# A change to a kernel

A Trainium2 kernel in raw Bass. Each change is traced through the code before it is run; then its result is given, and at the end why.

## The inputs

The reference program's inputs, by name, type and shape:

~~~text
L0_attn_x: float32 [2, 1024, 128]
L0_attn_W_Q: float32 [128, 128]
L0_attn_W_KV: float32 [128, 256]
L0_attn_W1: float32 [128, 128]
L0_attn_b1: float32 [128]
L0_attn_W2: float32 [128, 128]
L0_attn_b2: float32 [128]
L0_ffn_n1_w: float32 [128]
L0_ffn_n2_w: float32 [128]
L0_ffn_wq: float32 [128, 128]
L0_ffn_wk: float32 [128, 128]
L0_ffn_wv: float32 [128, 128]
L0_ffn_wo: float32 [128, 128]
L0_ffn_qn_w: float32 [8]
L0_ffn_kn_w: float32 [8]
L0_ffn_gate_w: float32 [4, 128]
L0_ffn_e0_up: float32 [256, 128]
L0_ffn_e0_down: float32 [128, 256]
L0_ffn_e1_w1: float32 [256, 128]
L0_ffn_e1_w2: float32 [256, 128]
L0_ffn_e1_down: float32 [128, 256]
L0_ffn_e2_l1: float32 [256, 128]
L0_ffn_e2_l2: float32 [256, 256]
L0_ffn_e2_l3: float32 [256, 256]
L0_ffn_e2_l4: float32 [128, 256]
L0_ffn_e3_down: float32 [128, 128]
L0_ffn_e3_up: float32 [256, 128]
L0_ffn_e3_out: float32 [128, 256]
L1_attn_W_K: float32 [16, 64, 128]
L1_attn_W_Q: float32 [16, 64, 128]
L1_attn_W_V: float32 [16, 64, 128]
L1_attn_W_O: float32 [128, 1024]
L1_ffn_Wg: float32 [128, 8]
L1_ffn_W11: float32 [8, 128, 256]
L1_ffn_W12: float32 [8, 128, 256]
L1_ffn_W2: float32 [8, 256, 128]
~~~

## The kernel

This version passes the check below. Parts that the changes do not touch are left out, as marked.

~~~python
from contextlib import ExitStack
import numpy as np
import concourse.bass as bass
from concourse import mybir
F32 = mybir.dt.float32
F32R = mybir.dt.float32r
I32 = mybir.dt.int32
U32 = mybir.dt.uint32
ALU = mybir.AluOpType
ACT = mybir.ActivationFunctionType
AX = mybir.AxisListType
P = 128
B, S, D = 2, 1024, 128
NT = B * S // P
TB = S // P
NC = B * S // 512
LN_EPS = 1e-5
RMS_EPS = 1.1920929e-07
MASKED = -1e30
LR = 1e-3
CS = 64
CHUNKS = S // CS
SWEEPS = 5
CONVERGED = 2.0 ** -11
H0, HD0 = 16, 8
HG = 4
QM = 24
M_ZERO = 32
# ... lines 29 to 31 left out
SLOTS = TILES1 * P
# ... lines 33 to 41 left out
def offsets(parts):
    at, out = 0, {}
    for name, n in parts:
        out[name] = (at, at + n)
        at += n
    return out, at
# ... lines 48 to 50 left out
    def __init__(self, sem, names):
        self.sem, self.names = sem, list(names)
        self.per_trip = len(self.names)
        self.index = {n: i + 1 for i, n in enumerate(self.names)}
    def at(self, name, trip, back=0):
        return trip * self.per_trip + (self.index[name] + self.per_trip * (1 - back))
def program(nc, x_in, w0_in, w1_in, out):
    with ExitStack() as ctx:
        def sb(name, shape, dt=F32):
            return ctx.enter_context(nc.sbuf_tensor(name, shape, dt))
        def sem(name):
            return ctx.enter_context(nc.semaphore(name))
        PS = ctx.enter_context(nc.psum_tensor("PS", [P, 8, 512], F32))
        by_expert = nc.dram_tensor("by_expert", (SLOTS, D), F32).ap()
        expert_out = nc.dram_tensor("expert_out", (SLOTS, D), F32).ap()
        X = sb("X", [P, NT, D])
        XT = sb("XT", [P, B * S + CS])
        ident = sb("ident", [P, P])
# ... lines 69 to 81 left out
        HI = pe_[:, :, :, :].rearrange("p h m n -> p (h m n)").rearrange("p (t n) -> p t n", t=NT)
        ZT = pe_[:, 2:4, :, :]
        QZ, SZ = (pe_[:, 2 * a:2 * a + 2, :, :].rearrange("p h m n -> p (h m) n") for a in range(2))
# ... lines 85 to 99 left out
        with nc.sbuf_tensor("qta", [P, HG, S], F32R) as qta, nc.sbuf_tensor("qtb", [P, HG, S], F32R) as qtb:
# ... lines 101 to 104 left out
        with ExitStack() as early:
            def sb0(name, shape, dt=F32):
                return early.enter_context(nc.sbuf_tensor(name, shape, dt))
# ... lines 108 to 122 left out
            STN = 3 * P + 2 * P + 2
# ... lines 124 to 134 left out
            XN = sb0("XN", [P, NT, D])
# ... lines 136 to 140 left out
        def area(n):
            taken[0] += n
            assert taken[0] <= 14336, taken
            return arena[:, taken[0] - n:taken[0]]
        QKV = area(NT * 3 * D).rearrange("p (t n) -> p t n", t=NT)
        LO = area(NT * 2 * D).rearrange("p (t n) -> p t n", t=NT)
# ... lines 147 to 154 left out
        def head_parts(name):
            return sb(name, [P, B * 2 * S], F32R).rearrange("p (b h n) -> p b h n", b=B, h=2)
        QA, KA, KB = (head_parts(n) for n in ("QA", "KA", "KB"))
        RAW = sb("RAW", [P, 2, S])
        VS = sb("VS", [P, B, TB, P])
        WOZ = sb("WOZ", [P, H1, D])
        NPROB = 3
        PN = sb("PN", [P, NPROB, S])
        PTB = sb("PTB", [P, 8 * 512])
        Z1 = sb("Z1", [P, 2, 512])
        mask_row = sb("mask_row", [P, S])
        NM = sb("NM", [P, 2 * TB])
        SM = sb("SM", [P, 2, 2 * TB])
        RS = sb("RS", [P, 2 * TB])
        XM = sb("XM", [P, NT, D])
        HB = sb("HB", [P, 4, 2 * P])
        YS = sb("YS", [P, 4 * D])
# ... lines 172 to 177 left out
        XGT, TH = scr[:, 0:512], scr[:, 512:1024].rearrange("p (j n) -> p j n", j=2)
        GV = wqkv_n[:, 0:2 * P]
        lo_ = W1_AT["wo"][0]
        XGS = W1[:, lo_:lo_ + 1024].rearrange("p (m c n) -> p m c n", m=2, c=4)
        lo_ = W1_AT["w11"][0]
        WST = W1[:, lo_:lo_ + 8 * 3 * HID].rearrange("p (j n) -> p j n", j=8)
        YG = [XM, W1[:, lo_:lo_ + NT * D].rearrange("p (t d) -> p t d", t=NT)]
        def w0(name, lo=0, hi=None):
            a, b = W0_AT[name]
            return W0[:, a + lo:(b if hi is None else a + hi)]
        def w1(name, lo=0, hi=None):
            a, b = W1_AT[name]
            return W1[:, a + lo:(b if hi is None else a + hi)]
# ... lines 191 to 194 left out
        N_CONST = 1
# ... lines 196 to 209 left out
            def pe(self, chunk, name, sweep=None):
                if name in self.pe0:
                    return chunk * self.tm + (2 + self.pe0.index(name))
                if name in self.pes:
                    return chunk * self.tm + sweep * len(self.pes) + (2 + len(self.pe0) + self.pes.index(name))
                return (chunk + 1) * self.tm + 1
            def dv(self, chunk, name, sweep=None):
                if name in self.dv0:
                    return chunk * self.td + (2 + self.dv0.index(name))
                if name in self.dvs:
                    return chunk * self.td + sweep * len(self.dvs) + (2 + len(self.dv0) + self.dvs.index(name))
                return chunk * self.td + (2 + len(self.dv0) + self.sweeps * len(self.dvs) + self.dv1.index(name))
            def dv_before(self, chunk, sweep):
                return chunk * self.td + sweep * len(self.dvs) + (1 + len(self.dv0))
            def ac(self, chunk, sweep=None):
                return chunk * self.ta + (2 if sweep is None else sweep + 3)
# ... lines 226 to 229 left out
        SWEEP_B = [(c, j) for c in range(2) for j in range(4 * c + 4)]
        NB = len(SWEEP_B)
        LAST = [3, NB - 1]
        TRIPS = B * H0 // HG
# ... lines 234 to 238 left out
        TURN_BANK = 7
        def turned(kind, half):
            return [(kind, half)] + [("copy", kind, half, h) for h in range(HG)]
# ... lines 242 to 250 left out
        for n in range(NB + 1):
            if n < NB:
                SECOND0 += [("st", n, h) for h in range(HG)]
            if n >= 1:
                SECOND0 += [("pv", n - 1)]
# ... lines 256 to 258 left out
        def train(q):
            steps = [("t", q, "base")]
            for k in range(SWEEPS):
                steps += [("t", q, "zc", k)]
                steps += [("t", q, "kvn")] if k + 1 == SWEEPS else []
                steps += [("t", q, "y", k), ("t", q, "ds", k), ("t", q, "dc", k)]
            return steps + [("t", q, "up")]
        def merge(turns, **streams):
            left = {name: list(items) for name, items in streams.items()}
            order = [left[name].pop(0) for name in turns]
            assert not any(left.values())
            return order
        SLOT = merge(("stsftssffstsffftststsfffstffsftfffffsftfstfsstsftfstfstsffsstfstfstfttsfstssftffftffffftff"
                 "tstsssfftssssstffstfstfststfsftsfstfsfstfstfsfstfftsfsstsstfsftffttfsftssfftsssfftfsftsf"), t=train(1) + train(0), f=FIRST0, s=SECOND0)
        SLOT_HEAD = merge(("fttftffffffftfffffffftfffftffftfftffftffffffffffffftfftfftfftffftfftfftfftffttfftfftfftfff"
                 "fft"), t=train(0), f=FIRST0)
        SLOT_TAIL = merge(("ssttssstsstsssstssssstssssstsstsststsssststststssstssssstststsssstssssstssssstssststs"), t=train(1), s=SECOND0)
        for half, last in ((0, ("st", 3, HG - 1)), (1, ("st", NB - 1, HG - 1))):
            assert SLOT.index(("tq2", half)) > SLOT.index(last)
        def is_turn(r):
            return r[0] in ("tk", "tq", "tq2", "to")
# ... lines 280 to 296 left out
        f0_act = Steps(sem("f0_scalar"), [("qa" if r[1] == "tq" else "qb",) + r[2:] for r in FIRST0 if r[0] == "copy"])
        s0_act = Steps(sem("s0_scalar"), [("ex",) + r[1:] for r in SECOND0 if r[0] == "st"])
        f0_dve = Steps(sem("f0_vector"), vector_steps(FIRST0))
        s0_dve = Steps(sem("s0_vector"), vector_steps(SECOND0))
        s0_keys, s0_queries, s0_values = sem("a0_keys_staged"), sem("a0_queries_staged"), sem("a0_values_staged")
        s0_masked = sem("s0_diagonal_masked")
        DIAG0 = [n for n, (c, j) in enumerate(SWEEP_B) if j >= 4 * c]
        UPDATE = ["w1", "b1", "b1c", "w2", "b2", "b2c"]
        tpe, tact, tdve = [], [], []
        for q in range(2):
            tpe += [(q, "base")]
            tdve += [(q, n) for n in ("zbt", "zb", "vbt", "vb")]
            for k in range(SWEEPS):
                last = k + 1 == SWEEPS
                tpe += ([(q, "zc", k)] if k else []) + ([(q, "kvn")] if last else [])
                tpe += [(q, n, k) for n in ("yt", "ym", "ds", "dc")] + [(q, "kk") if last else (q, "ss", k)]
                tact += [(q, "th", k)] + ([(q, "kvn")] if last else [])
                tdve += ([(q, "z", k)] if k else []) + [(q, n, k) for n in ("st", "sm")]
                tdve += [] if k else [(q, "cd"), (q, "cm")]
                tdve += [(q, n, k) for n in ("dyt", "u", "dym", "d", "g3", "dz")] + [(q, "g1") if last else (q, "g2", k)]
                tdve += [] if k else [(q, "cc"), (q, "co")]
            tpe += [(q, "up1"), (q, "up2")]
            tdve += [(q, n) for n in UPDATE]
        t_pe, t_act, t_dve = Steps(sem("ttt_products"), tpe), Steps(sem("ttt_scalar"), tact), \
            Steps(sem("ttt_vector"), tdve)
        t_pool = Steps(sem("ttt_chunk_staged"), [(0, "xc"), (1, "xc")])
        units = []
        def unit(name, blocks, rhs, then, dst):
            units.append((name, blocks, rhs, then, dst))
        HU = {}
        def slot(name):
            HU.setdefault(name, len(HU))
            return HU[name]
        def layer(tag, wname, k_blocks, m_blocks, src, then):
            for m in range(m_blocks):
                blocks = [w0(wname, kb * 128 * m_blocks + m * 128, kb * 128 * m_blocks + m * 128 + 128)
                          for kb in range(k_blocks)]
                rhs = [None] * k_blocks if src is None else [slot((src, kb)) for kb in range(k_blocks)]
                unit((tag, m), blocks, rhs, then, slot((tag, m)) if then != "none" else None)
# ... lines 336 to 353 left out
        DOWN = {0: ("e0_down", "e0h"), 1: ("e1_down", "e1v"), 2: ("e2_l4", "e2c"), 3: ("e3_out", "e3b")}
# ... lines 355 to 366 left out
        def unit_freed(u):
            then = units[u][3]
            return (m0_act, ("u", u)) if then == "gelu" else (m0_dve, ("sg", u) if then == "silu" else ("tm", u))
        def two(name):
            return sem(name + "_0"), sem(name + "_1")
        ROUNDS = B * H1 // 2
        TURNS = [(u, k) for u in range(2 * TB) for k in range((u // 2 + 4) // 4)]
        GROUPS = [range(0, 4), range(4, 6), range(6, 8)]
        GROUP_OF = {i: g for g, tiles_ in enumerate(GROUPS) for i in tiles_}
        PAIRS = range(0, TB, 2)
        S_BANK = [u % 4 if u < 8 else 2 * (u % 2) for u in range(2 * TB)]
        S_AFTER = {0: (14,), 1: (14,), 2: (15,), 3: (15,), 8: (4, 5), 9: (6, 7)}
        S_AFTER.update({u: (u - 4,) for u in range(4, 8)})
        S_AFTER.update({u: (u - 2,) for u in range(10, 16)})
        Z_BANK = 6
        RING = (4, 5, 7)
        def steps1(text):
            steps = []
            for word in text.split():
                name = word.rstrip("'+")
                kind = name.rstrip("0123456789.")
                late = word.count("'") - word.count("+")
                steps.append(((kind,) + tuple(int(n) for n in name[len(kind):].split(".")), late))
            return steps
# ... lines 391 to 400 left out
        MOE_FROM, BATCHES = 4, TILES1 // 4
        ROUTER_STEPS = 2
        MOE = ("mt", "mc", "mu", "mg", "mh", "md", "my")
        ONCE = {"send": range(MOE_FROM - B, MOE_FROM), "cm": (ROUNDS - 1,)}
# ... lines 405 to 456 left out
        counts(PE1, S=scored, T=turned, pv=weighed, w=added, q=staged1, k=staged1, v=staged1,
               mt=tok_turned, mu=up_made, md=down_made)
# ... lines 459 to 472 left out
        def after(e, item, r):
            if r >= (MOE_FROM if item[0] in MOE else 0):
                s, n = done1[item, r]
                e.wait_ge(s, n)
        def after_ring(e, item, r):
            if ring_before[item, r] is not None:
                after(e, *ring_before[item, r])
        def after_all(e, items, r):
            last = {}
            for item in items:
                s, n = done1[item, r]
                last[s.name] = max(last.get(s.name, (0, s))[0], n), s
            for n, s in last.values():
                e.wait_ge(s, n)
        pe_all = pe_[:, :, :, :].rearrange("p h m n -> p (h m n)")
        def half_of(g, r):
            return (ROUNDS_PER * r + g) % 2
        ROUNDS_PER = len(GROUPS)
        def probs(g, r):
            n = 512 if g == 0 else 256
            return (pe_all, PTB[:, :])[half_of(g, r)].rearrange("p (h j n) -> p h j n", h=2, n=n)
        def columns(i):
            return slice((i - GROUPS[GROUP_OF[i]][0]) * P, (i - GROUPS[GROUP_OF[i]][0] + 1) * P)
        def prob_rows(u, r):
            return PN[:, (2 * TB * r + u) % NPROB, 0:(u // 2 + 1) * P]
        def scores_of(u):
            w = (u // 2 + 1) * P
            banks = PS[:, S_BANK[u]:S_BANK[u] + (w + 511) // 512, :]
            return banks.rearrange("p a n -> p (a n)")[:, 0:w]
        def turned_to(u, k, r):
            i, h = u // 2, u % 2
            n = min(4, i + 1 - 4 * k)
            return (probs(GROUP_OF[i], r)[:, h, 4 * k:4 * k + n, columns(i)],
                    PS[:, ring_bank[("T", u, k), r], 0:n * P].rearrange("p (j n) -> p j n", j=n))
        def z_to(g, r):
            n = len(GROUPS[g]) * P
            return Z1[:, half_of(g, r), 0:n], PS[:, Z_BANK, 0:n]
        def raw_to(kind, c, r):
            return RAW[:, ("q", "k").index(kind), 512 * c:512 * (c + 1)], PS[:, ring_bank[(kind, c), r], :]
        def values_to(c, r):
            return (VS[:, r % 2, 4 * c:4 * c + 4, :],
                    PS[:, ring_bank[("v", c), r], :].rearrange("p (t n) -> p t n", t=4))
        def tokens_to(r):
            return XGT, PS[:, ring_bank[("mt", 0), r], :]
        def out_to(r):
            return YS[:, :], PS[:, ring_bank[("md", 0), r], :]
        def batch(r):
            return r - MOE_FROM
        def head_rows(h):
            return slice(h * HD1, (h + 1) * HD1)
# ... lines 523 to 540 left out
        def parity(sweep):
            return (sweep + SWEEPS) % 2
        def chunk_before(q):
            return (0, 0) if q else (1, 1)
        def wait(e, steps, name, trip, back=0):
            e.wait_ge(steps.sem, steps.at(name, trip, back))
        def tiles(ap, t, n=1):
            return ap[:, bass.ds(t, n), :]
# ... lines 549 to 598 left out
        def _(pool):
            count = [0]
            def link(ins):
                count[0] += 1
                ins.then_inc(pool_chain, 1)
                pool.wait_ge(pool_chain, count[0])
# ... lines 605 to 631 left out
            def ttt(run):
                with pool.Fori(0, CHUNKS) as c:
                    pool.wait_ge(run.mm, c * run.tm + 1)
                    src = XT[:, 0:B * S].rearrange("p (b s) -> p b s", b=B)[:, :, bass.ts(c, CS)]
                    pool.tensor_copy(xc[:, :, :], src).then_inc(run.staged, 1)
# ... lines 637 to 642 left out
            def heads(ap, b, g, off):
                v = ap[:, b * TB:(b + 1) * TB, bass.ds(g * (HG * HD0) + off, HG * HD0)]
                return v.rearrange("p t (h e) -> p t h e", h=HG)
            def put(tm, at):
                return tm.rearrange("p t (h n) -> p t h n", h=HG)[:, :, :, at:at + HD0]
            def tokens(q, pair):
                p, back = chunk_before(q)
                wait(pool, t_pe, (p, "kvn"), pair, back)
                at = pair * (2 * CS) + (q + 1) * CS
                for e in range(B):
                    ins = pool.tensor_copy(xc[:, e, :], XT[:, bass.ds(at + e * S, CS)])
                ins.then_inc(t_pool.sem, 1)
            def keys(trip, b, g):
                wait(pool, f0_pe, ("tk", 1), trip, 1)
                pool.tensor_copy(put(tmk, 0), heads(QKV, b, g, D))
                pool.tensor_copy(put(tmk, HD0), heads(LO, b, g, D))
                pool.tensor_copy(put(tmk, 2 * HD0), heads(QKV, b, g, D)).then_inc(s0_keys, 1)
            def queries(b, g):
                tmq = tmqs[:, b, :, :]
                pool.tensor_copy(put(tmq, 0), heads(QKV, b, g, 0))
                pool.tensor_copy(put(tmq, HD0), heads(QKV, b, g, 0))
                pool.tensor_copy(put(tmq, 2 * HD0), heads(LO, b, g, 0))
                pool.memset(tmq.rearrange("p t (h n) -> p t h n", h=HG)[:, :, :, QM:QM + 1], 0.0)\
                    .then_inc(s0_queries, 1)
            def values(trip, b, g):
                wait(pool, s0_pe, ("pv", NB - 1), trip, 1)
                pool.tensor_copy(put(tmv, 0), heads(QKV, b, g, 2 * D)).then_inc(s0_values, 1)
            def diagonals(trip, some):
                for n in some:
                    wait(pool, s0_act, ("ex", n, HG - 1), trip)
                    block = pe_[:, :, n % 2, 0:P]
                    pool.affine_select(out=block, in_=block, compare_op=ALU.is_ge, fill=0.0, base=0,
                                       pattern=[[0, HG], [1, P]], channel_multiplier=-1).then_inc(s0_masked, 1)
            def slot(s, before, b, g, more):
                values(before, b, g)
                tokens(1, before)
                diagonals(before, DIAG0[0:4])
                if more:
                    keys(s + 1, b, g + 1)
                    wait(pool, f0_pe, ("tq2", 1), before)
                    queries(b, g + 1)
                tokens(0, s)
                diagonals(before, DIAG0[4:8])
# ... lines 686 to 715 left out
            def send(b):
                pool.wait_ge(routed, 1)
                pool.wait_ge(slots_cleared, 48)
                for t in range(TB * b, TB * (b + 1)):
                    for k in range(2):
                        pool.indirect_dma_start(
                            by_expert[:, :], bass.IndirectOffsetOnAxis(idx[:, t, k:k + 1], 0), XM[:, t, :], None,
                            bounds_check=SLOTS - 1, oob_is_err=False).then_inc(dispatched, 16)
                pool.wait_ge(dispatched, 32 * TB * (b + 1))
            for item, r in rounds(POOL1):
# ... lines 726 to 758 left out
            for t in range(NT):
                for k in range(2):
                    pool.indirect_dma_start(YG[t // TB][:, 2 * (t % TB) + k, :], None, expert_out[:, :],
                                            bass.IndirectOffsetOnAxis(idx[:, t, k:k + 1], 0),
                                            bounds_check=SLOTS - 1, oob_is_err=False).then_inc(fetched[t], 16)
        @block.scalar
        def _(act):
            act.sem_inc(f0_act.sem, f0_act.per_trip)
            act.sem_inc(s0_act.sem, s0_act.per_trip)
            act.sem_inc(m0_act.sem, m0_act.per_trip)
            act.sem_inc(t_act.sem, t_act.per_trip)
            act.sem_inc(ttt_full.th, 1)
            act.wait_ge(const_ready, N_CONST)
            def norm(layer):
                act.wait_ge(ln_var[layer], NT)
                act.activation(sd[:, :], mv[:, :, 1], ACT.Sqrt, bias=eps[:, 0:1]).then_inc(ln_sd[layer], 1)
                for c in range(NC):
                    act.wait_ge(xt_ps[layer], c + 1)
                    act.copy(XT[:, c * 512:(c + 1) * 512], PS[:, c, :]).then_inc(xt_done[layer], 1)
# ... lines 778 to 792 left out
            def ttt(run):
                with act.Fori(0, CHUNKS) as c:
                    act.wait_ge(run.mm, run.pe(c, "kv"))
                    act.copy(kv[:, :, :], PS[:, 0, :].rearrange("p (a n) -> p a n", a=4)).then_inc(run.th, 1)
                    with act.Fori(0, run.trips) as trip:
                        for par in range(2):
                            sweep = trip * 2 + par
                            act.wait_ge(run.ew, run.dv(c, "z", sweep))
                            act.activation(th[:, :, :], zh[:, :, :], ACT.Tanh).then_inc(run.th, 1)
            act.wait_ge(a0_zero, 1)
            act.wait_ge(first_kv, 1)
            act.copy(kvs[:, 0, :, :], PS[:, 1, :].rearrange("p (a n) -> p a n", a=4)).then_inc(first_copy, 1)
            def slot(order, s, before):
                for r in order:
                    if r[0] == "t" and r[2] == "kvn":
                        q = r[1]
                        wait(act, t_pe, r[1:], before if q else s)
                        act.copy(kvs[:, 1 - q, :, :], PS[:, 1, :].rearrange("p (a n) -> p a n", a=4))\
                            .then_inc(t_act.sem, 1)
                    elif r[0] == "t" and r[2] == "zc":
                        _, q, _, k = r
                        src = zh if k else zb
                        wait(act, t_dve, (q, "z", k) if k else (q, "zb"), before if q else s)
                        act.activation(th[:, :, :], src[:, :, :], ACT.Tanh).then_inc(t_act.sem, 1)
                    elif r[0] == "copy":
                        _, kind, half, h = r
                        dst = qta if kind == "tq" else qtb
                        rows = slice(32 * h, 32 * h + 32)
                        wait(act, f0_pe, (kind, half), s)
                        act.copy(dst[rows, h, 512 * half:512 * (half + 1)], PS[rows, TURN_BANK, :])\
                            .then_inc(f0_act.sem, 1)
                    elif r[0] == "st":
                        _, n, h = r
                        c, j = SWEEP_B[n]
                        w = 512 * (c + 1) - max(512 * c, P * j)
                        wait(act, s0_pe, r, before)
                        if n >= 2:
                            wait(act, s0_pe, ("pv", n - 2), before)
                        act.activation(pe_[:, h, n % 2, 0:w], PS[:, 4 + h % 2, 0:w], ACT.Exp, scale=HD0 ** -0.5)\
# ... lines 832 to 860 left out
            def gate(layer, experts):
                act.wait_ge(gl_sub[layer], 1)
                act.activation(ge[:, :, 0:experts], lg[:, :, 0:experts], ACT.Exp).then_inc(gl_exp[layer], 1)
            gate(0, E0)
            with act.Fori(0, NC) as c:
                for u, (name, _, _, then, dst) in enumerate(units):
# ... lines 867 to 871 left out
                    else:
                        act.activation(e1t[:, name[1], :], PS[:, u % 6, :], ACT.Tanh, scale=0.5)\
                            .then_inc(m0_act.sem, 1)
            norm(1)
# ... lines 876 to 934 left out
        def _(dve):
            count = [0]
            def link(ins):
                count[0] += 1
                ins.then_inc(dve_chain, 1)
                dve.wait_ge(dve_chain, count[0])
# ... lines 941 to 959 left out
            def rms(which):
                squares = LO[:, :, 0:D]
                for t in range(NT):
                    dve.tensor_tensor_reduce(squares[:, t, :], XN[:, t, :], XN[:, t, :], 1.0, 0.0, ALU.mult, ALU.add,
                                             ssq[:, t:t + 1]).then_inc(rms_ss[which], 1)
# ... lines 965 to 994 left out
            def ttt(run):
                n = P // 2
                with dve.Fori(0, CHUNKS) as c:
                    dve.wait_ge(run.th, run.ac(c))
                    dve.tensor_scalar(vb[:, 0, :], kv[:, 2, :], 1.0 / D, ST_B2C, ALU.mult, ALU.subtract)\
                        .then_inc(run.ew, 1)
                    dve.scalar_tensor_tensor(vb[:, 1, :], kv[:, 3, :], 1.0 / D, ST_B2, ALU.mult,
                                             ALU.subtract).then_inc(run.ew, 1)
                    dve.wait_ge(run.mm, run.pe(c, "base"))
                    dve.scalar_tensor_tensor(g1[:, :], PS[:, 1, 0:P], 1.0, lr_mask_h[:, :], ALU.add, ALU.mult)\
                        .then_inc(run.ew, 1)
                    dve.tensor_scalar(zb[:, 0, :], PS[:, 1, P:2 * P], ST_B1C, 0.5, ALU.add, ALU.mult)\
                        .then_inc(run.ew, 1)
                    dve.scalar_tensor_tensor(zb[:, 1, :], PS[:, 1, 2 * P:3 * P], 0.5, ST_B1, ALU.mult, ALU.add)\
                        .then_inc(run.ew, 1)
                    dve.memset(gr[:, 1, :, :], 0.0).then_inc(run.ew, 1)
                    with dve.Fori(0, run.trips) as trip:
                        for par in range(2):
                            sweep = trip * 2 + par
                            dve.wait_ge(run.mm, run.pe(c, "zc", sweep))
                            dve.wait_ge(run.ew, run.dv_before(c, sweep))
                            dve.tensor_tensor(zh[:, :, :], PS[:, 0, 0:2 * P].rearrange("p (a n) -> p a n", a=2),
                                              zb[:, :, :], ALU.add).then_inc(run.ew, 1)
                            dve.wait_ge(run.th, run.ac(c, sweep))
                            dve.scalar_tensor_tensor(sl[:, :, :], th[:, :, :], 1.0, zh[:, :, :], ALU.add, ALU.mult)\
                                .then_inc(run.ew, 1)
                            dve.wait_ge(run.mm, run.pe(c, "ys", sweep))
                            dve.scalar_tensor_tensor(g2[:, :], PS[:, 0, 2 * P:3 * P], 1.0, lr_mask[:, :], ALU.add,
                                                     ALU.mult).then_inc(run.ew, 1)
                            dve.wait_ge(run.ew, run.dv(c, "s", sweep))
                            dve.scalar_tensor_tensor(du[:, :], th[:, 1, :], 1.0, sl[:, 1, :], ALU.subtract,
                                                     ALU.mult).then_inc(run.ew, 1)
                            dve.wait_ge(run.ew, run.dv(c, "u", sweep))
                            dve.scalar_tensor_tensor(dd[:, :], th[:, 1, :], 1.0, du[:, :], ALU.add,
                                                     ALU.subtract).then_inc(run.ew, 1)
                            dve.wait_ge(run.mm, run.pe(c, "yc", sweep))
# ... lines 1031 to 1041 left out
                    dve.wait_ge(run.mm, run.pe(c, "up"))
                    dve.scalar_tensor_tensor(st[:, 0:3 * P], PS[:, 0, 0:3 * P], -LR, st[:, 0:3 * P], ALU.mult,
                                             ALU.add).then_inc(run.ew, 1)
                    dve.scalar_tensor_tensor(ST_B1, PS[:, 0, 3 * P:4 * P], -LR / 2, ST_B1, ALU.mult, ALU.add)\
                        .then_inc(run.ew, 1)
                    dve.scalar_tensor_tensor(ST_B2, PS[:, 1, 0:P], -LR / D, ST_B2, ALU.mult, ALU.add)\
                        .then_inc(run.ew, 1)
                    dve.scalar_tensor_tensor(ST_B1C, PS[:, 1, P:P + 1], -LR, ST_B1C, ALU.mult, ALU.add)\
                        .then_inc(run.ew, 1)
                    dve.scalar_tensor_tensor(ST_B2C, PS[:, 1, P + 1:P + 2], -LR / D, ST_B2C, ALU.mult, ALU.add)\
                        .then_inc(run.ew, 1)
                dve.wait_ge(run.ew, CHUNKS * run.td + 1)
            def train_step(trip, q, name, k=None):
                def on(dep, *a):
                    wait(dve, t_dve, (q, dep) + a, trip)
                def done(ins):
                    ins.then_inc(t_dve.sem, 1)
                gd = None if k is None else gr[:, parity(k), :, :]
                src = zh if k else zb
                if name == "base":
                    wait(dve, t_pe, (q, "base"), trip)
                    p, back = chunk_before(q)
                    wait(dve, t_dve, (p, "b2c"), trip, back)
                    wait(dve, t_act, (p, "kvn"), trip, back)
                    done(dve.tensor_scalar(zb[:, 0, :], PS[:, 0, P:2 * P], ST_B1C, 0.5, ALU.add, ALU.mult))
                    done(dve.scalar_tensor_tensor(zb[:, 1, :], PS[:, 0, 2 * P:3 * P], 0.5, ST_B1, ALU.mult, ALU.add))
                    done(dve.tensor_scalar(vb[:, 0, :], kvs[:, q, 2, :], 1.0 / D, ST_B2C, ALU.mult, ALU.subtract))
                    done(dve.scalar_tensor_tensor(vb[:, 1, :], kvs[:, q, 3, :], 1.0 / D, ST_B2, ALU.mult,
                                                  ALU.subtract))
                elif name == "zc":
                    if k:
                        wait(dve, t_pe, (q, "zc", k), trip)
                        on("sm", k - 1)
                        done(dve.tensor_tensor(zh[:, :, :], PS[:, 0, 0:2 * P].rearrange("p (a n) -> p a n", a=2),
                                               zb[:, :, :], ALU.add))
                    wait(dve, t_act, (q, "th", k), trip)
                    on("z", k) if k else on("zb")
                    for i in range(2):
                        done(dve.scalar_tensor_tensor(sl[:, i, :], th[:, i, :], 1.0, src[:, i, :], ALU.add, ALU.mult))
                    if k == 0:
                        check_difference()
                        on("cd")
                        done(check_maxima())
                elif name == "y":
                    wait(dve, t_pe, (q, "yt", k), trip)
                    if k == 0:
                        on("cm")
                    done(dve.scalar_tensor_tensor(gd[:, 0, :], PS[:, 1, 0:P], 1.0 / D, vb[:, 0, :], ALU.mult,
                                                  ALU.subtract))
                    on("sm", k)
                    done(dve.scalar_tensor_tensor(du[:, :], th[:, 1, :], 1.0, sl[:, 1, :], ALU.subtract, ALU.mult))
                    wait(dve, t_pe, (q, "ym", k), trip)
                    done(dve.scalar_tensor_tensor(gd[:, 1, :], PS[:, 0, 2 * P:3 * P], 1.0 / D, vb[:, 1, :], ALU.mult,
                                                  ALU.subtract))
                    on("u", k)
                    done(dve.scalar_tensor_tensor(dd[:, :], th[:, 1, :], 1.0, du[:, :], ALU.add, ALU.subtract))
                elif name == "ds":
                    wait(dve, t_pe, (q, "ds", k), trip)
                    done(dve.tensor_tensor(g3[:, :], PS[:, 1, 3 * P:4 * P], lr_mask[:, :], ALU.mult))
                elif name == "dc":
                    wait(dve, t_pe, (q, "dc", k), trip)
                    on("d", k)
                    done(dve.scalar_tensor_tensor(gd[:, 2, :], PS[:, 0, 3 * P:4 * P], 0.5, dd[:, :], ALU.mult,
                                                  ALU.mult))
                    if k + 1 < SWEEPS:
                        wait(dve, t_pe, (q, "ss", k), trip)
                        done(dve.scalar_tensor_tensor(g2[:, :], PS[:, 1, 2 * P:3 * P], 1.0, lr_mask[:, :], ALU.add,
                                                      ALU.mult))
                    else:
                        wait(dve, t_pe, (q, "kk"), trip)
                        next_g1().then_inc(t_dve.sem, 1)
                    if k == 0:
                        on("cm")
                        done(check_bounds())
                        on("cc")
                        done(check_keep())
                elif name == "up":
                    for dst, bank, lo, hi, by in ((ST_W1, 0, 0, P, -LR), (ST_B1, 0, P, 2 * P, -LR / 2),
                                                  (ST_B1C, 0, 2 * P, 2 * P + 1, -LR),
                                                  (st[:, P:3 * P], 1, 0, 2 * P, -LR), (ST_B2, 1, 2 * P, 3 * P, -LR / D),
                                                  (ST_B2C, 1, 3 * P, 3 * P + 1, -LR / D)):
                        if lo == 0:
                            wait(dve, t_pe, (q, ("up1", "up2")[bank]), trip)
                        done(dve.scalar_tensor_tensor(dst, PS[:, bank, lo:hi], by, dst, ALU.mult, ALU.add))
            def check_difference(last=False):
                ins = dve.tensor_tensor(grc[:, 6:8, :], gr[:, 1, 1:3, :], gr[:, 0, 1:3, :], ALU.subtract)
                if last:
                    return ins
                ins.then_inc(t_dve.sem, 1)
            def check_maxima():
                return dve.tensor_reduce(cmax[:, :], grc[:, 4:8, :], AX.X, ALU.max, apply_absolute_value=True)
            def check_bounds():
                return dve.scalar_tensor_tensor(cin[:, :], cmax[:, 0:2], CONVERGED, cmax[:, 2:4], ALU.mult, ALU.is_ge)
            def check_keep():
                return dve.tensor_tensor(okay[:, :], okay[:, :], cin[:, :], ALU.min)
            def next_g1():
                return dve.scalar_tensor_tensor(g1[:, :], PS[:, 1, 2 * P:3 * P], 1.0, lr_mask_h[:, :], ALU.add,
                                                ALU.mult)
            link(dve.memset(grc[:, :, :], 0.0))
# ... lines 1141 to 1190 left out
            slot(SLOT_TAIL, TRIPS, TRIPS - 1, 0, TRIPS // 2 - 1)
            dve.wait_ge(t_dve.sem, t_dve.at((1, "b2c"), TRIPS - 1))
            link(check_difference(last=True))
            link(check_maxima())
# ... lines 1195 to 1207 left out
            with dve.If(settled == 0):
                dve.tensor_copy(st[:, :], st0[:, :]).then_inc(ttt_reset, 1)
                dve.wait_ge(ttt_reset, 1)
                ttt(ttt_full)
# ... lines 1212 to 1251 left out
                def rows(v):
                    return v.unsqueeze(2).broadcast_to([P, NT, n])
# ... lines 1254 to 1268 left out
                    def other(k):
                        return p_[:, :, f:f + 1].broadcast_to([P, NT, k])
# ... lines 1271 to 1500 left out
        def _(pe):
# ... lines 1502 to 1504 left out
            pe.wait_ge(const_ready, N_CONST)
            def turn(layer, src, ready, done, first_bank=0):
                for t in range(NT):
                    if ready is not None:
                        pe.wait_ge(ready, t + 1)
                    ins = pe.transpose(PS[:, first_bank + t // 4, (t % 4) * P:(t % 4 + 1) * P], src[:, t, :],
                                       ident[:, :])
                    if t % 4 == 3:
                        ins.then_inc(done, 1)
            turn(0, XN, ln_done[0], xt_ps[0])
            pe.wait_ge(qkv_w, 1)
# ... lines 1516 to 1521 left out
            def mm(*args, **kw):
                return pe.matmul(*args, skip_group_check=True, **kw)
            def ttt(run):
                def ps(bank, k):
                    return PS[:, bank, k * P:(k + 1) * P]
                xcv = xc[:, :, :].rearrange("p b s -> p (b s)")
                with pe.Fori(0, CHUNKS) as c:
# ... lines 1529 to 1534 left out
                    mm(ps(0, 3), xcv, wv, start=True, stop=True).then_inc(run.mm, 1)
                    pe.wait_ge(run.th, run.ac(c))
                    mm(ps(1, 0), kv[:, 0, :], kv[:, 0, :], start=True, stop=True)
                    mm(ps(1, 1), ST_W1, kv[:, 0, :], start=True, stop=True)
                    mm(ps(1, 2), kv[:, 0, :], ST_W1, start=True, stop=True).then_inc(run.mm, 1)
                    with pe.Fori(0, run.trips) as trip:
                        for par in range(2):
                            sweep = trip * 2 + par
                            dyo, dzo = gr[:, 1 - par, 1, :], gr[:, 1 - par, 2, :]
                            dyt = gr[:, par, 0, :]
                            s_t, s_tm = sl[:, 0, :], sl[:, 1, :]
                            pe.wait_ge(run.ew, run.dv_before(c, sweep))
                            mm(ps(0, 0), dzo, g1[:, :], start=True, stop=True)
                            mm(ps(0, 1), g1[:, :], dzo, start=True, stop=True).then_inc(run.mm, 1)
                            pe.wait_ge(run.ew, run.dv(c, "s", sweep))
                            mm(ps(0, 2), s_t, s_t, start=True, stop=True)
                            mm(ps(1, 0), ST_W2, s_t, start=True, stop=False)
                            mm(ps(1, 1), s_t, ST_W2, start=False, stop=False).then_inc(run.mm, 1)
                            pe.wait_ge(run.ew, run.dv(c, "g2", sweep))
                            mm(ps(1, 0), dyo, g2[:, :], start=False, stop=False)
                            mm(ps(1, 1), g2[:, :], dyo, start=False, stop=True).then_inc(run.mm, 1)
                            pe.wait_ge(run.ew, run.dv(c, "dy", sweep))
                            mm(ps(0, 3), dyt, dyt, start=True, stop=True)
                            mm(ps(1, 2), dyt, ST_W2T, start=True, stop=False).then_inc(run.mm, 1)
                            pe.wait_ge(run.ew, run.dv(c, "g3", sweep))
                            mm(ps(1, 2), g3[:, :], s_tm, start=False, stop=True).then_inc(run.mm, 1)
                    pe.wait_ge(run.ew, run.dv_before(c, run.sweeps))
                    dy, dz, s_tm = gr[:, 1, 1, :], gr[:, 1, 2, :], sl[:, 1, :]
                    mm(ps(0, 0), kv[:, 1, :], dz, start=True, stop=True)
                    mm(ps(0, 1), s_tm, dy, start=True, stop=True)
# ... lines 1565 to 1569 left out
            def train_step(trip, q, name, k=None):
                def ps(bank, i):
                    return PS[:, bank, i * P:(i + 1) * P]
                def on(dep, *a):
                    wait(pe, t_dve, (q, dep) + a, trip)
                s_t, s_tm = sl[:, 0, :], sl[:, 1, :]
                p, back = chunk_before(q)
                if name == "base":
                    wait(pe, t_dve, (p, "b1c"), trip, back)
                    wait(pe, t_act, (p, "kvn"), trip, back)
                    mm(ps(0, 1), ST_W1, kvs[:, q, 0, :], start=True, stop=True)
                    mm(ps(0, 2), kvs[:, q, 0, :], ST_W1, start=True, stop=True).then_inc(t_pe.sem, 1)
                elif name == "zc" and k:
                    dzo = gr[:, 1 - parity(k), 2, :]
                    on("dz", k - 1)
                    mm(ps(0, 0), dzo, g1[:, :], start=True, stop=True)
                    mm(ps(0, 1), g1[:, :], dzo, start=True, stop=True).then_inc(t_pe.sem, 1)
                elif name == "kvn":
                    wait(pe, t_pool, (q, "xc"), trip)
                    on("g2", SWEEPS - 2)
                    keys_values().then_inc(t_pe.sem, 1)
                elif name == "y":
                    on("st", k)
                    if k + 1 == SWEEPS:
                        wait(pe, t_act, (q, "kvn"), trip)
                    ins = mm(ps(1, 0), ST_W2, s_t, start=True, stop=not k)
                    if k:
                        dyo = gr[:, 1 - parity(k), 1, :]
                        ins = mm(ps(1, 0), dyo, g2[:, :], start=False, stop=True)
                    ins.then_inc(t_pe.sem, 1)
                    ins = mm(ps(0, 2), s_t, ST_W2, start=True, stop=not k)
                    if k:
                        ins = mm(ps(0, 2), g2[:, :], dyo, start=False, stop=True)
                    ins.then_inc(t_pe.sem, 1)
                elif name == "ds":
                    dyt = gr[:, parity(k), 0, :]
                    on("dyt", k)
                    mm(ps(1, 3), dyt, dyt, start=True, stop=True).then_inc(t_pe.sem, 1)
                    on("dym", k)
                    mm(ps(0, 3), dyt, ST_W2T, start=True, stop=False)
                elif name == "dc":
                    on("g3", k)
                    mm(ps(0, 3), g3[:, :], s_tm, start=False, stop=True).then_inc(t_pe.sem, 1)
                    if k + 1 < SWEEPS:
                        mm(ps(1, 2), s_t, s_t, start=True, stop=True).then_inc(t_pe.sem, 1)
                    else:
                        kt = kvs[:, 1 - q, 0, :]
                        mm(ps(1, 2), kt, kt, start=True, stop=True).then_inc(t_pe.sem, 1)
                elif name == "up":
                    on("dz", SWEEPS - 1)
                    dy, dz = gr[:, 1, 1, :], gr[:, 1, 2, :]
                    mm(ps(0, 0), kvs[:, q, 1, :], dz, start=True, stop=True)
                    mm(ps(0, 1), ones[:, :], dz, start=True, stop=True)
                    mm(PS[:, 0, 2 * P:2 * P + 1], dz, ones[:, 0:1], start=True, stop=True).then_inc(t_pe.sem, 1)
                    on("g1")
                    mm(ps(1, 0), s_tm, dy, start=True, stop=True)
                    mm(ps(1, 1), dy, s_tm, start=True, stop=True)
                    mm(ps(1, 2), ones[:, :], dy, start=True, stop=True)
                    mm(PS[:, 1, 3 * P:3 * P + 1], dy, ones[:, 0:1], start=True, stop=True).then_inc(t_pe.sem, 1)
            def keys_values():
                xcv = xc[:, :, :].rearrange("p b s -> p (b s)")
                wk, wv = w0("wk_ttt"), w0("wv_ttt")
                mm(PS[:, 1, 0:P], wk, xcv, start=True, stop=True)
                mm(PS[:, 1, P:2 * P], xcv, wk, start=True, stop=True)
                mm(PS[:, 1, 2 * P:3 * P], wv, xcv, start=True, stop=True)
                return mm(PS[:, 1, 3 * P:4 * P], xcv, wv, start=True, stop=True)
# ... lines 1636 to 1766 left out
            def gate(layer, weights, experts, bank):
                for t in range(NT):
                    ins = pe.matmul(PS[:, bank, t * experts:(t + 1) * experts], XT[:, t * P:(t + 1) * P], weights,
                                    start=True, stop=True)
                ins.then_inc(gl_ps[layer], 1)
# ... lines 1772 to 1928 left out
def pack(parts, made):
    cols = []
    for name, n in parts:
        a = np.asarray(made[name], np.float32).reshape(P, n)
        cols.append(a)
    return np.ascontiguousarray(np.concatenate(cols, axis=1))
def blocks_of(wt):
    k, n = wt.shape
    return wt.reshape(k // P, P, n).transpose(1, 0, 2).reshape(P, -1)
# ... lines 1938 to 1960 left out
def kernel(**inputs):
    from concourse import bacc
    from concourse.bass_utils import run_bass_kernel_spmd
    x, w0, w1 = layout(inputs)
    nc = bacc.Bacc("TRN2", target_bir_lowering=False, num_devices=1)
    args = [nc.dram_tensor(n, a.shape, F32, kind="ExternalInput").ap()
            for n, a in (("x", x), ("w0", w0), ("w1", w1))]
    out = nc.dram_tensor("out", (B * S, D), F32, kind="ExternalOutput").ap()
    program(nc, *args, out)
    r = run_bass_kernel_spmd(nc, [{"x": x, "w0": w0, "w1": w1}], core_ids=[0])
    return r.results[0]["out"].reshape(B, S, D)
~~~

## The check

Each version is built for the chip and then run in the instruction-level simulator with its race detector on. The run must end, and the outputs must be finite and agree with the reference within bounds. A version can fail by a data race, a semaphore race, a deadlock, NaN or inf, wrong values, a read of memory that it has not written, or a refusal by the build. The simulator fills memory that was never written with NaN and refuses most reads of bytes that still belong to an earlier tile. The race detector takes semaphore waits and drains, with what follows from them, as order. Queue order serves between TensorE's matmuls and transposes, except in the row-tile case below; on another engine it does not order a compute instruction's write after an earlier compute instruction's read, whatever the distance. It also counts as data races, when nothing orders them, two engines on one PSUM bank and 32-partition quadrant, reads included; two matmuls from different row tiles of one tiling mode into one bank and quadrant; and two Pool instructions in which different Q7 cores both read or both write the same 16 partitions, the cores being counted from each operand's start partition. A wait on an engine's compute instruction covers its earlier compute instructions. Most reads of SBUF or PSUM bytes last written under another tensor's name are refused, padding included.

## Change 1, to the kernel above

~~~diff
--- before.py
+++ after.py
@@ -311,7 +311,7 @@
                 tpe += ([(q, "zc", k)] if k else []) + ([(q, "kvn")] if last else [])
                 tpe += [(q, n, k) for n in ("yt", "ym", "ds", "dc")] + [(q, "kk") if last else (q, "ss", k)]
                 tact += [(q, "th", k)] + ([(q, "kvn")] if last else [])
-                tdve += ([(q, "z", k)] if k else []) + [(q, n, k) for n in ("st", "sm")]
+                tdve += [(q, n, k) for n in ("st", "sm")]
                 tdve += [] if k else [(q, "cd"), (q, "cm")]
                 tdve += [(q, n, k) for n in ("dyt", "u", "dym", "d", "g3", "dz")] + [(q, "g1") if last else (q, "g2", k)]
                 tdve += [] if k else [(q, "cc"), (q, "co")]
@@ -811,9 +811,13 @@
                             .then_inc(t_act.sem, 1)
                     elif r[0] == "t" and r[2] == "zc":
                         _, q, _, k = r
-                        src = zh if k else zb
-                        wait(act, t_dve, (q, "z", k) if k else (q, "zb"), before if q else s)
-                        act.activation(th[:, :, :], src[:, :, :], ACT.Tanh).then_inc(t_act.sem, 1)
+                        if k:
+                            wait(act, t_pe, (q, "zc", k), before if q else s)
+                            wait(act, t_dve, (q, "d", k - 1), before if q else s)
+                        else:
+                            wait(act, t_dve, (q, "zb"), before if q else s)
+                        src = PS[:, 0, 0:2 * P].rearrange("p (a n) -> p a n", a=2) if k else zb[:, :, :]
+                        act.activation(th[:, :, :], src, ACT.Tanh).then_inc(t_act.sem, 1)
                     elif r[0] == "copy":
                         _, kind, half, h = r
                         dst = qta if kind == "tq" else qtb
@@ -1057,7 +1061,7 @@
                 def done(ins):
                     ins.then_inc(t_dve.sem, 1)
                 gd = None if k is None else gr[:, parity(k), :, :]
-                src = zh if k else zb
+                src = [PS[:, 0, i * P:(i + 1) * P] if k else zb[:, i, :] for i in range(2)]
                 if name == "base":
                     wait(dve, t_pe, (q, "base"), trip)
                     p, back = chunk_before(q)
@@ -1069,15 +1073,13 @@
                     done(dve.scalar_tensor_tensor(vb[:, 1, :], kvs[:, q, 3, :], 1.0 / D, ST_B2, ALU.mult,
                                                   ALU.subtract))
                 elif name == "zc":
+                    wait(dve, t_act, (q, "th", k), trip)
                     if k:
                         wait(dve, t_pe, (q, "zc", k), trip)
-                        on("sm", k - 1)
-                        done(dve.tensor_tensor(zh[:, :, :], PS[:, 0, 0:2 * P].rearrange("p (a n) -> p a n", a=2),
-                                               zb[:, :, :], ALU.add))
-                    wait(dve, t_act, (q, "th", k), trip)
-                    on("z", k) if k else on("zb")
+                    else:
+                        on("zb")
                     for i in range(2):
-                        done(dve.scalar_tensor_tensor(sl[:, i, :], th[:, i, :], 1.0, src[:, i, :], ALU.add, ALU.mult))
+                        done(dve.scalar_tensor_tensor(sl[:, i, :], th[:, i, :], 1.0, src[i], ALU.add, ALU.mult))
                     if k == 0:
                         check_difference()
                         on("cd")
@@ -1582,8 +1584,8 @@
                 elif name == "zc" and k:
                     dzo = gr[:, 1 - parity(k), 2, :]
                     on("dz", k - 1)
-                    mm(ps(0, 0), dzo, g1[:, :], start=True, stop=True)
-                    mm(ps(0, 1), g1[:, :], dzo, start=True, stop=True).then_inc(t_pe.sem, 1)
+                    mm(ps(0, 0), dzo, g1[:, :], start=False, stop=True)
+                    mm(ps(0, 1), g1[:, :], dzo, start=False, stop=True).then_inc(t_pe.sem, 1)
                 elif name == "kvn":
                     wait(pe, t_pool, (q, "xc"), trip)
                     on("g2", SWEEPS - 2)
@@ -1607,6 +1609,9 @@
                     mm(ps(1, 3), dyt, dyt, start=True, stop=True).then_inc(t_pe.sem, 1)
                     on("dym", k)
                     mm(ps(0, 3), dyt, ST_W2T, start=True, stop=False)
+                    if k + 1 < SWEEPS:
+                        for i in range(2):
+                            mm(ps(0, i), ident[:, :], zb[:, i, :], start=True, stop=False)
                 elif name == "dc":
                     on("g3", k)
                     mm(ps(0, 3), g3[:, :], s_tm, start=False, stop=True).then_inc(t_pe.sem, 1)
~~~

### Trace

1. The hunks, in order.
   - `tdve`: drops `(q,"z",k)` for k≥1, which touches the `t_dve` numbering.
   - ACT `zc`: for k≥1, tanh reads `PS[:, 0, 0:2 * P]` after waits on `t_pe` "zc" k and `t_dve` "d" k-1.
   - DVE `src`: becomes a list of PSUM bank 0 halves (k≥1) or `zb` halves.
   - DVE `zc`: the add into `zh` goes, and `st`/`sm` read `src[i]`.
   - PE `zc`: both matmuls into bank 0 columns 0:256 become `start=False`.
   - PE `ds`: for k<4, two identity matmuls put `zb` into those columns with `start=True`.

2. Counts. The old list per q was 4 + 13 (k=0) + 4·10 + 6 = 63 entries. The new one has 59, because four "z" entries go, and the DVE loses exactly four increments. The list of q=0 now runs zbt 1, zb 2, vbt 3, vb 4, st0 5, sm0 6, cd 7, cm 8, dyt0 9, u0 10, dym0 11, d0 12, g3 13, dz0 14, g2 15, cc 16, co 17, st1 18, sm1 19. `per_trip` is 118, so `at` for trip 0 gives 136 for st1 and 137 for sm1. The printed numbering and increments agree.

3. ACT `zc`. Could tanh of sweep k overwrite `th` while the DVE still reads it? The last readers are "u" and "d" of k-1. The new wait on ("d", k-1) covers both, and "sm" before them. `wait(act, t_pe, (q, "zc", k), ...)` covers the matmuls. A ScalarE PSUM read of fp32 is legal. This closes.

4. Could a cycle arise from the reordered waits? At k=1, PE zc1 needs dz0, ACT th1 needs PE zc1 and d0, and the DVE needs th1 and PE zc1. All of these come from earlier steps of the stream, so there is no cycle.

5. ACT against DVE on bank 0. `st` and `sm` of k≥1 read PS bank 0, and tanh also reads it. `wait(dve, t_act, (q, "th", k), trip)` now stands first in the branch, so tanh has finished. Each `scalar_tensor_tensor` takes one tensor from PSUM and `th` from SBUF, which is legal (one PSUM tensor at most). This closes.

6. PE against DVE on bank 0 after zc1. On the DVE the loop is
   `for i in range(2): done(dve.scalar_tensor_tensor(sl[:, i, :], th[:, i, :], 1.0, src[i], ALU.add, ALU.mult))`.
   For k=1, st1 reads `PS[:, 0, 0:128]` and raises `t_dve` to 136. Then sm1 reads `PS[:, 0, 128:256]` and raises it to 137. On the PE, step "y" does `on("st", k)`, which waits for 136, then issues `mm(ps(1, 0), ST_W2, s_t, ...)` and `mm(ps(1, 0), dyo, g2...)` in bank 1, then `mm(ps(0, 2), s_t, ST_W2, start=True, stop=not k)` into bank 0, columns 256:384.

7. Does anything put sm1 before that matmul? The `sm` value 137 is not awaited in "y". At k=4 the extra wait is on ACT's "kvn", which does not follow from sm4. The next PE wait on this vector stream is `on("dyt", k)` in "ds", after the ps(0,2) writes. The old version was safe because "z" read PSUM into `zh` ahead of "st", so "st" covered the last bank 0 read, and "sm" took only SBUF. That wait no longer covers the last read.

8. Are the columns disjoint enough to be safe? No. The Trainium skill's PSUM page states that PE, ScalarE and VectorE accesses collide by bank and 32-partition quadrant, different addresses included. Both sides here span 128 partitions of bank 0, so all four quadrants meet. In time they also come close: the PE starts on completion of st1, which is when sm1 is just beginning or in flight.

9. Could an interleaved attention step order them? Between zc1 and y1 the merged strings place some "f" or "s" items (SLOT_HEAD has three, `tffft`). The PE body of `slot` is left out, so a PE wait there on a later DVE step cannot be excluded for one particular gap. The hazard recurs for k=1..4, q=0 and 1, in head, tail and every slot, and each gap would need such a wait. The printed dependency is `on("st", k)`.

10. The identity matmuls. Could they overwrite data still being read? `on("dym", k)` precedes them, which covers sm and the ps(0,2) read. `ident` and `zb` are fp32 in SBUF and `zb` is written at "base". So ordering is sound there.

11. The written bits in bank 0, sweep 0. `mm(ps(0, 3), dyt, ST_W2T, start=True, stop=False)` opens a group. The identity matmul for i=0 has `start=True` and clears the bits of the whole 2 KiB bank; i=1 clears them again. In "dc", `mm(ps(0, 3), g3[:, :], s_tm, start=False, stop=True)` finds its bits clear and overwrites, so `dyt·W2T` is lost. In zc1, ps(0,0) finds its bits clear too (cleared by i=1) and overwrites, so `zb[:, 0]` is lost; ps(0,1) accumulates. The PSUM page describes exactly this second `first_mm` effect. Fast-path numbers are wrong for k=0..3.

12. Would that reach the output? At k=4 no identity matmuls run, so dz4 contains `dyt·W2T` while dz3 does not. `check_difference` compares parity 1 (k=4) with parity 0 (k=3) against 2^-11, and a difference of this size should fail it. `dve.If(settled == 0)` then restores `st0` and runs `ttt(ttt_full)`, which the change leaves alone. The lines that form `settled` are left out. The numeric fault may therefore be hidden by the slow path, and it would show only at the end in any case.

13. Weighing. The bank 0 conflict between `sm` and the ps(0,2) matmul comes in the first training step, well before any output is compared, and needs no particular data. The lost accumulation is certain by the bits but may be masked by the fallback. The forecast is a data race: a VectorE read and a TensorE write on one PSUM bank, with only "st" awaited.

Verdict before the run: it fails with a data race (chance of passing: 4 in 100).

### Result

The version failed with a data race.

~~~text
PsumBankConflict: PSUM bank conflict (core 0): PE WRITE(PS) and the earlier DVE READ(PS) both use PSUM bank 0, partitions 0-31, and nothing orders them: the earlier instruction is DVE instruction #173 and engine PE is only synchronized with DVE instructions through #172.
Prior Instruction I-5791 : DVE TensorScalarPtr out=[dt.float32@sl_set+128:[[256, 128], [1, 128]]] in=[dt.float32@th_set+128:[[256, 128], [1, 128]], 1, dt.float32@PS_set+128:[[4096, 128], [1, 128]]] op0=AluOpType.add reverse0=False op1=AluOpType.mult reverse1=False apply_transpose=False is_tensor_scalar_addr=False is_scalar_tensor_tensor=True is_tensor_tensor_scan=False negate_second_output=False  update:S[ttt_vector]++1
Current Instruction I-11570 :  PE Matmult out=[dt.float32@PS_set+256:[[4096, 128], [1, 128]]] in=[dt.float32@st_set+128:[[642, 128], [1, 128]], dt.float32@sl_set:[[256, 128], [1, 128]]] start_tensor_calc=True stop_tensor_calc=False tile_size=(128, 128) tile_position=(0, 0) 
~~~

## Trying a fix

Steps 6 and 7 found the race: PE matmul I-11570 writes `PS` +256 in bank 0 after #172, st4, while #173, sm4, reads +128. Step 11's bit loss is mended too: `ps(0, 3)` already clears the bank, so both identity matmuls need `start=False`. PE must await "sm" before `ps(0, 2)`.

~~~diff
--- before.py
+++ after.py
@@ -1600,4 +1600,5 @@
                         ins = mm(ps(1, 0), dyo, g2[:, :], start=False, stop=True)
                     ins.then_inc(t_pe.sem, 1)
+                    on("sm", k)
                     ins = mm(ps(0, 2), s_t, ST_W2, start=True, stop=not k)
                     if k:
@@ -1612,5 +1613,5 @@
                     if k + 1 < SWEEPS:
                         for i in range(2):
-                            mm(ps(0, i), ident[:, :], zb[:, i, :], start=True, stop=False)
+                            mm(ps(0, i), ident[:, :], zb[:, i, :], start=False, stop=False)
                 elif name == "dc":
                     on("g3", k)
~~~

The "sm" wait orders the last VectorE read of bank 0 before `ps(0, 2)`. It adds no increment and no cycle, since "sm" needs only "th" and "zc". The identity matmuls find clear bits and overwrite, `ps(0, 3)` keeps its bits, and the "zc" products then add onto `zb`. What remains is a left-out line that starts a group in bank 0 between "ds" and the next "zc", or a rounding difference; both look unlikely. Chance of passing: 88 in 100.

The patched version passed the check.

The run confirms that the patch is accepted; it was not run on a chip. `on("sm", k)` cures the race and gives up the overlap of `sm` with the `ps(0, 2)` product. At k=0 it is stricter than needed, since `sm` then reads `zb`; there the forecast's "needs only "th" and "zc"" is false: the code has `on("zb")`. The `start=False` hunk was not tested alone, and the forecast's remark on left-out lines is a guess.

## Why change 1 failed

Two rules apply, both on the Trainium skill's PSUM page; the message reports a breach of the first alone. Accesses of two engines conflict by bank and 32-partition quadrant, not by address; before the change "z" made the last read of columns 0:256 and came ahead of `st`, so `on("st", k)` covered it. A first matmul clears the written bits of its whole bank in the quadrants it writes, so a later start there makes the next product of a group still open overwrite its partial sum instead of adding to it; before the change "zc" opened and closed its own products.

On a chip. If the two overlap in time, that page says overlapping TensorE writes and VectorE reads raise `PSUM_COLLISION` and can return wrong data (not run).

The trace in hindsight. The forecast was right. Steps 6 to 8 decided it: the bank and the order only through `st` are in the message; the value 137 and the lost cover of "z" come from the code. The message names no sweep: that the pair is the one of k=4 is inferred. Step 11 stops one sweep short: the identity matmuls of k=3 make zc4 overwrite `zb[:, 0]` too, so sweep 4 is also wrong.

Step 9 left a doubt over the unprinted PE body of `slot`; the result settles that nothing there orders the reported pair. Step 12 rests on the left-out lines that form `settled`. The patched version also mends the bits of step 11, but its pass does not show whether that fault alone would have failed the check or been hidden by the restart in `ttt_full`, nor which path gave the output.

To carry over. When a change removes a copy out of PSUM and lets later instructions read the bank directly, find the new last reader and check that the next TensorE write to any columns of that bank, in a quadrant that was read, is ordered after it. When it also preloads the bank, check which start clears the written bits of the groups still open there.
